# A change to a kernel

A Trainium2 kernel in raw Bass. Each change is traced through the code before it is run; then its result is given, and at the end why.

## The inputs

From the reference program:

~~~python
kernel_name = 'mk_adj_preln_d1_adj_r2_a1c786'
_drawn_inputs = setup_inputs
def setup_inputs(seed: int=0):
    np.random.seed(seed)
    _w = jnp.asarray
    def _rec_inputs():
        import jax
        import jax.numpy as jnp
        _gk = jax.random.key(seed)
        x = -0.0005207 + 1.001 * jax.random.normal(jax.random.fold_in(_gk, 1), (8, 1024, 64), jnp.float32)
        _a = jax.random.bernoulli(jax.random.fold_in(_gk, 2), 0.0078125, (8, 1024, 1024))
        adj = _a.astype(jnp.int32)
        return (x, adj)
    x, adj = _rec_inputs()
    def _L0_gnn_setup():
        import jax, jax.numpy as jnp
        import numpy as np
        B, M, D, H, NBT = (128, 128, 64, 8, 5)
        NEG_SLOPE = 0.2
        key = jax.random.key(seed)
        ks = jax.random.split(key, 10)
        s = 1.0 / np.sqrt(D)
        sp = 1.0 / np.sqrt(D * H)
        return {'atom_embeddings': jax.random.normal(ks[0], (B, M, D), dtype=jnp.float32), 'edges': jax.random.randint(ks[1], (B, M, M), 0, NBT, dtype=jnp.int32), 'Wq': jax.random.normal(ks[2], (D, D * H), dtype=jnp.float32) * s, 'bq': jnp.zeros((D * H,), dtype=jnp.float32), 'Wk': jax.random.normal(ks[3], (D, D * H), dtype=jnp.float32) * s, 'bk': jnp.zeros((D * H,), dtype=jnp.float32), 'Wv': jax.random.normal(ks[4], (D, D * H), dtype=jnp.float32) * s, 'bv': jnp.zeros((D * H,), dtype=jnp.float32), 'edge_bias': jax.random.normal(ks[5], (NBT, H), dtype=jnp.float32) * 0.1, 'Wp': jax.random.normal(ks[6], (D * H, D), dtype=jnp.float32) * sp, 'bp': jnp.zeros((D,), dtype=jnp.float32)}
    _L0_gnn_all = _L0_gnn_setup()
    _L0_gnn_in = {k: v for k, v in _L0_gnn_all.items() if k in ('Wq', 'bq', 'Wk', 'bk', 'Wv', 'bv', 'edge_bias', 'Wp', 'bp')}
    del _L0_gnn_all
    return {'x': x, 'adj': adj, 'L0_gnn_Wq': _L0_gnn_in['Wq'], 'L0_gnn_bq': _L0_gnn_in['bq'], 'L0_gnn_Wk': _L0_gnn_in['Wk'], 'L0_gnn_bk': _L0_gnn_in['bk'], 'L0_gnn_Wv': _L0_gnn_in['Wv'], 'L0_gnn_bv': _L0_gnn_in['bv'], 'L0_gnn_edge_bias': _L0_gnn_in['edge_bias'], 'L0_gnn_Wp': _L0_gnn_in['Wp'], 'L0_gnn_bp': _L0_gnn_in['bp']}
def setup_inputs(seed=0):
    import zlib
    import numpy as np
    out = dict(_drawn_inputs(seed))
    spreads = {'L0_gnn_bq': (0.0, 0.8),
     'L0_gnn_bk': (0.0, 0.8),
     'L0_gnn_bv': (0.0, 0.1),
     'L0_gnn_bp': (0.0, 0.1)}
    factors = {'L0_gnn_edge_bias': 6.929}
    for name, (base, spread) in spreads.items():
        noise = np.random.default_rng([zlib.crc32(name.encode()), seed]).standard_normal(out[name].shape)
        drawn = base * np.exp(spread * noise) if base else spread * noise
        out[name] = jnp.asarray(drawn.astype(out[name].dtype))
    for name, factor in factors.items():
        out[name] = (out[name] * factor).astype(out[name].dtype)
    return out
~~~

## The kernel

This version passes the check below. Parts that the changes do not touch are left out, as marked.

~~~python
from contextlib import ExitStack
import concourse.bass as bass
from concourse import mybir
ALU = mybir.AluOpType
ACT = mybir.ActivationFunctionType
AX_X = mybir.AxisListType.X
F32 = mybir.dt.float32
F32R = mybir.dt.float32r
BF16 = mybir.dt.bfloat16
I32 = mybir.dt.int32
P = 128
NEG = -(2.0 ** 100)
LEAST = -3.0e38
EPS = 1e-5
def preln_graph_attention(nc, x, adj, Wq, bq, Wk, bk, Wv, bv, edge_bias, Wp, bp, out):
    B, M, D = x.shape
    H = edge_bias.shape[1]
    assert (D, H, M % (8 * P)) == (64, 8, 0) and M == 1024
    TILES = B * M // P
    TPG = M // P
# ... lines 21 to 29 stand in the diff
    adj_tiles = adj.rearrange("b (t p) n -> (b t) p n", p=P)
    with ExitStack() as ctx:
        def sb(name, shape, dt=F32):
# ... lines 33 to 44 stand in the diff
        out_const = sb("out_const", [P, D])
# ... lines 46 to 68 stand in the diff
                         for i in range(3))
        bq_col, bk_col, bv_col, bqk = (temp[:, 2816 + 4 * i:2820 + 4 * i] for i in range(4))
        bp_row = temp[0:1, 2832:2896]
        eb_row = temp[0:1, 2896:2904].rearrange("p (c a) -> p a c", a=2)
        ones = temp[:, 2944:3072]
        wp_bv = temp[:, 3072:3328].rearrange("p (c d) -> p c d", c=PAIRS)
        head_const = temp[:, 3328:3336]
        h_doubled = temp[:, 4096:6144].rearrange("p (s t a d) -> p s t a d", s=4, t=MT, a=2)
        row_sum = temp[:, 3392:3456]
        row_var = temp[:, 3456:3520]
        row_std = temp[:, 3520:3584]
        row_rstd = temp[:, 3584:3648]
        u_parts = sb("u_parts", [P, H], F32R)
        bank = [ctx.enter_context(nc.psum_tensor(f"bank{i}", [P, 1024 if i < 2 else 512], F32)) for i in range(6)]
        score_banks = bank[0:2]
        turn_banks = bank[2:4]
        o_bank = bank[4]
        misc = bank[5]
# ... lines 87 to 90 left out
        ones_ready = sem("ones_ready")
# ... lines 92 to 94 left out
        h_ready = sem("h_ready")
# ... lines 96 to 100 left out
        folded = sem("folded")
        h_doubled_ready = sem("h_doubled_ready")
        h_turned = sem("h_turned")
        h_hi = sem("h_hi")
# ... lines 105 to 110 stand in the diff
        v_copied = sem("v_copied")
        q_products = sem("q_products")
        q_hi = sem("q_hi")
# ... lines 114 to 130 stand in the diff
        out_products = sem("out_products")
        res_ready = sem("res_ready")
# ... lines 133 to 140 stand in the diff
            for i in range(2):
                sp.dma_start(x_all[:, 32 * i:32 * i + 32, :], x_tiles[:, 32 * i:32 * i + 32, :]).then_inc(x_in[i], 16)
            for dst, src in ((wq_in, Wq), (wk_in, Wk), (wv_in, Wv),
                             (wp_in, Wp.rearrange("(c p) d -> p c d", p=P))):
                sp.dma_start(dst, src).then_inc(weights_in, 16)
            for dst, src in ((bq_col, bq), (bk_col, bk), (bv_col, bv)):
                with nc.allow_non_contiguous_dma(reason="three vectors of 512"):
                    sp.dma_start(dst, src.rearrange("(c p) -> p c", p=P)).then_inc(weights_in, 16)
            sp.dma_start(bp_row, bp.rearrange("(a d) -> a d", a=1)).then_inc(weights_in, 16)
            sp.dma_start(temp[0:1, 2896:2904], edge_bias[1:2, :]).then_inc(weights_in, 16)
# ... lines 151 to 174 stand in the diff
        def _(pool):
            nc.gpsimd.memset(ident[:, :], 0.0).then_inc(ident_zero, 1)
            pool.wait_ge(ident_zero, 1)
# ... lines 178 to 184 stand in the diff
                pool.nop(nofuse=True)
                nc.gpsimd.tensor_scalar(masks[:, t, :], adj_in[:, t % 2, :], 1.0, 0.0, ALU.min, ALU.max)\
                    .then_inc(clamped, 1)
                pool.wait_ge(clamped, k + 1)
# ... lines 189 to 198 stand in the diff
                    pool.wait_ge(h_turned, k - 3)
# ... lines 200 to 215 stand in the diff
            pe.wait_ge(ident_ready, 1)
            for src, dst, c0 in ((wq_in, turn_banks[0], 0), (wk_in, turn_banks[0], 256), (wv_in, turn_banks[1], 0)):
                for c in range(PAIRS):
                    last = pe.transpose(dst[:, c0 + D * c:c0 + D * c + D], src[:, P * c:P * c + P], ident[0:D, 0:D])
            last.then_inc(w_turned, 1)
            pe.wait_ge(wT_ready, 3)
            pe.wait_ge(ones_ready, 1)
            pe.wait_ge(bias_products, PAIRS + 1)
            for a in range(2):
                rows = slice(D * a, D * a + D)
                first, second = score_banks[a][:, 0:512], score_banks[a][:, 512:1024]
# ... lines 227 to 234 left out
                last = pe.matmul(sums, ones[0:1, :], eb_row[:, a, :], start=False, stop=True)
            last.then_inc(fold_ready, 1)
# ... lines 237 to 239 left out
            pe.matmul(turn_banks[0][:, 0:D], ones[0:1, :], bp_row, start=False, stop=True).then_inc(fold_ready, 1)
            pe.wait_ge(h_ready, 2)
            pe.wait_ge(folded, 6)
            def turn_h(k):
                if k >= 4:
                    pe.wait_ge(h_lo, k - 3)
                pe.wait_ge(h_doubled_ready, 2 * k + 2)
                dst = score_banks[k % 4 // 2][:, 512 * (k % 2):512 * (k % 2) + 512]
                for t in range(MT):
                    last = pe.transpose(dst[:, P * t:P * t + P],
                                        h_doubled[:, k % 4, t].rearrange("p a d -> p (a d)"), ident[:, :])
                last.then_inc(h_turned, 1)
            def beta_block(k):
# ... lines 253 to 345 stand in the diff
                t = slice(32 * i, 32 * i + 32)
                act.wait_ge(ln_step, 2 * i + 2)
                nc.scalar.activation(x_sq[:, t, :], x_all[:, t, :], ACT.Square).then_inc(squares_ready, 1)
# ... lines 349 to 352 left out
            u_hi = u_parts[0:D, :].rearrange("p (c a) -> p a c", a=2)
            for a in range(2):
                nc.scalar.activation(g_hi[:, a], score_banks[a][0:D, 0:256].rearrange("p (c d) -> p c d", d=D),
                                     ACT.Copy, scale=QSCALE).then_inc(hi_weights, 1)
                nc.scalar.activation(u_hi[:, a], score_banks[a][0:D, 256:260], ACT.Copy, scale=QSCALE)\
# ... lines 358 to 420 stand in the diff
                t = slice(32 * i, 32 * i + 32)
                dve.wait_ge(x_in[i], 16)
                nc.vector.tensor_reduce(row_sum[:, t], x_all[:, t, :], AX_X, ALU.add).then_inc(ln_step, 1)
                dve.wait_ge(ln_step, 2 * i + 1)
                nc.vector.scalar_tensor_tensor(x_all[:, t, :], row_sum[:, t].unsqueeze(2).to_broadcast([P, 32, D]),
                                               -1.0 / D, x_all[:, t, :], ALU.mult, ALU.add).then_inc(ln_step, 1)
            dve.wait_ge(squares_ready, 2)
            nc.vector.tensor_reduce(row_sum, x_sq, AX_X, ALU.add).then_inc(bias_products, 1)
            dve.wait_ge(weights_in, 16 * 9)
            dve.wait_ge(bias_products, 1)
            nc.vector.tensor_scalar(row_var, row_sum, 1.0 / D, EPS, ALU.mult, ALU.add).then_inc(ln_step, 1)
# ... lines 432 to 436 left out
            for dst, src in ((wqT, turn_banks[0][:, 0:256]), (wkT, turn_banks[0][:, 256:512]),
                             (wvT, turn_banks[1][:, 0:256])):
                nc.vector.tensor_copy(dst, src.rearrange("p (c d) -> p c d", d=D)).then_inc(wT_ready, 1)
            dve.wait_ge(std_ready, 1)
            nc.vector.reciprocal(row_rstd, row_std).then_inc(ln_step, 1)
            dve.wait_ge(ln_step, 6)
            for i in range(2):
                t = slice(32 * i, 32 * i + 32)
                nc.vector.scalar_tensor_tensor(h_rows[:, t, :], x_all[:, t, :], 0.0,
                                               row_rstd[:, t].unsqueeze(2).to_broadcast([P, 32, D]),
                                               ALU.max, ALU.mult).then_inc(h_ready, 1)
# ... lines 448 to 452 left out
            for a in range(2):
                rows = slice(D * a, D * a + D)
                first, second = score_banks[a][:, 0:512], score_banks[a][:, 512:1024]
                nc.vector.scalar_tensor_tensor(g_lo[:, a], first[0:D, 0:256].rearrange("p (c d) -> p c d", d=D),
                                               QSCALE, g_hi[:, a].bitcast(F32), ALU.mult, ALU.subtract)
                nc.vector.scalar_tensor_tensor(u_lo[:, a], first[0:D, 256:260], QSCALE, u_hi[:, a].bitcast(F32),
                                               ALU.mult, ALU.subtract).then_inc(folded, 1)
                nc.vector.tensor_copy(vp[rows, :, :], second[rows, 0:256].rearrange("p (c d) -> p c d", d=D))
                nc.vector.tensor_scalar(q_bias[rows, :], second[rows, 256:260], QSCALE, None, ALU.mult)\
                    .then_inc(folded, 1)
                nc.vector.tensor_copy(head_const.rearrange("p (c a) -> p a c", a=2)[:, a],
                                      (o_bank, misc)[a][:, 0:PAIRS])
# ... lines 465 to 471 stand in the diff
            for k in range(2 * B):
                last = nc.vector.tensor_tensor(beta[:, 32 * k:32 * k + 32].rearrange("p (h t) -> p h t", h=H),
# ... lines 474 to 551 stand in the diff
    import numpy as _np
    import concourse.bacc as _bacc
    from concourse import mybir as _mybir
# ... lines 555 to 557 left out
    for name in _INS:
        a = _np.ascontiguousarray(inputs[name])
        arrays[f"in_{name}_dram"] = a
        args.append(nc.dram_tensor(f"in_{name}_dram", a.shape, _mybir.dt.from_np(a.dtype), kind="ExternalInput").ap())
# ... lines 562 to 566 left out
~~~

## The check

Each version is built for the chip and then run in the instruction-level simulator with its race detector on. The run must end, and the outputs must be finite and agree with the reference within bounds. A version can fail by a data race, a semaphore race, a deadlock, NaN or inf, wrong values, a read of memory that it has not written, or a refusal by the build. The simulator fills memory that was never written with NaN and refuses most reads of bytes that still belong to an earlier tile.

## Change 1, to the kernel above

~~~diff
--- before.py
+++ after.py
@@ -21,9 +21,12 @@
     MT = TPG // 2
     BLK = MT * P
     PAIRS = H // 2
-    GPB = 2 * H
-    LAG = 3
+    UNITS = 2 * H * MT
     QSCALE = 1.0 / 8.0
+    RELU, Y, TURN, EXP = 3, 4, 5, 6
+    PV, O_COPY, DEN, DEN_INV, ROWS, NORM, PAIR, PROJECT, FINAL = 15, 22, 21, 22, 23, 24, 25, 26, 27
+    QT = 5
+    K0 = 20
     x_tiles = x.rearrange("b (t p) d -> p (b t) d", p=P)
     x_blocks = x.rearrange("b (k t p) d -> (b k) p t d", p=P, t=MT)
     out_blocks = out.rearrange("b (k t p) d -> (b k) p t d", p=P, t=MT)
@@ -33,12 +36,12 @@
             return ctx.enter_context(nc.sbuf_tensor(name, shape, dt))
         def sem(name):
             return ctx.enter_context(nc.semaphore(name))
-        h_twice_hi = sb("h_twice_hi", [P, B * M], F32R)
-        h_twice_lo = sb("h_twice_lo", [P, B * M], F32R)
-        h_rows = sb("h_rows", [P, TILES, D])
-        v_ones = sb("v_ones", [P, TPG, D + 1])
-        beta = sb("beta", [P, 4 * TILES * 2])
-        beta_quarter = sb("beta_quarter", [P, 4 * TILES * 2])
+        h_twice_hi = sb("h_twice_hi", [P, 2 * M], F32R)
+        h_twice_lo = sb("h_twice_lo", [P, 2 * M], F32R)
+        v_next = sb("v_next", [P, TPG, D])
+        v_now = sb("v_now", [P, TPG, D])
+        ones_col = sb("ones_col", [P, 1])
+        beta = sb("beta", [P, B * UNITS])
         g_parts = sb("g_parts", [P, H * D], F32R)
         q_bias = sb("q_bias", [P, PAIRS])
         vp = sb("vp", [P, PAIRS, D])
@@ -46,23 +49,29 @@
         ident = sb("ident", [P, P])
         w = sb("w", [P, 8, M])
         r = sb("r", [P, 2, M])
-        pt = sb("pt", [P, 2, TPG, BLK])
+        pt = sb("pt", [P, 2, 2, TPG, BLK])
+        sum4 = sb("sum4", [P, TPG // 2, BLK])
+        sum2 = sb("sum2", [P, TPG // 4, BLK])
+        sum1 = sb("sum1", [P, 2, BLK])
         masks = sb("masks", [P, TPG, M], BF16)
         adj_in = sb("adj_in", [P, 2, M], I32)
-        qt = sb("qt", [P, 2, BLK], F32R)
-        o_copy = sb("o_copy", [D + 1, BLK])
-        o_norm = sb("o_norm", [P, MT, 2, D])
+        qt = sb("qt", [P, 2, 2, BLK], F32R)
+        o_copy = sb("o_copy", [P, BLK])
+        o_norm = sb("o_norm", [P, MT, 2 * D])
         o_turned = sb("o_turned", [P, PAIRS, BLK])
         x_res = sb("x_res", [P, 2, MT, D])
         out_rows = sb("out_rows", [P, 2, MT, D])
         wmax = sb("wmax", [P, 2, MT])
-        vmax = sb("vmax", [P, MT])
-        vmax_leaky = sb("vmax_leaky", [P, MT])
-        shift = sb("shift", [P, MT])
-        den_inv = sb("den_inv", [P, MT])
+        shift_neg = sb("shift_neg", [P, MT])
+        shift = sb("shift", [P, 2, MT])
+        den_inv = sb("den_inv", [P, MT * 2])
+        h_store = nc.dram_tensor("h_store", (P, TILES, D), F32, kind="Internal").ap()
+        hi_store = nc.dram_tensor("hi_store", (P, B * M), F32, kind="Internal").ap()
+        lo_store = nc.dram_tensor("lo_store", (P, B * M), F32, kind="Internal").ap()
         x_all = w[:, 0:4, :].rearrange("p s (t d) -> p (s t) d", d=D)
         x_sq = w[:, 4:8, :].rearrange("p s (t d) -> p (s t) d", d=D)
-        temp = pt[:, :, :, :].rearrange("p s t m -> p (s t m)")
+        temp = pt[:, :, :, :, :].rearrange("p s a t m -> p (s a t m)")
+        h_rows = temp[:, 8192:12288].rearrange("p (t d) -> p t d", d=D)
         wq_in, wk_in, wv_in = (temp[0:D, 512 * i:512 * i + 512] for i in range(3))
         wp_in = temp[:, 1536:1792].rearrange("p (c d) -> p c d", c=PAIRS)
         wqT, wkT, wvT = (temp[:, 2048 + 256 * i:2304 + 256 * i].rearrange("p (c d) -> p c d", c=PAIRS)
@@ -105,6 +114,10 @@
         h_lo = sem("h_lo")
         beta_products = sem("beta_products")
         beta_ready = sem("beta_ready")
+        h_stored = sem("h_stored")
+        parts_stored = [sem(f"parts_stored{i}") for i in range(4)]
+        parts_in = sem("parts_in")
+        v_in = sem("v_in")
         adj_landed = [sem(f"adj_landed{i}") for i in range(2)]
         clamped = sem("clamped")
         masks_ready = sem("masks_ready")
@@ -114,17 +127,19 @@
         q_lo = sem("q_lo")
         scores_ready = sem("scores_ready")
         scores_taken = sem("scores_taken")
-        vmax_ready = sem("vmax_ready")
-        leaky_ready = sem("leaky_ready")
+        neg_ready = sem("neg_ready")
         shift_ready = sem("shift_ready")
         relu_ready = sem("relu_ready")
         y_ready = sem("y_ready")
         y_turned = sem("y_turned")
         probs_ready = sem("probs_ready")
+        pair_sums = sem("pair_sums")
+        key_sums = sem("key_sums")
         pv_done = sem("pv_done")
         o_copied = sem("o_copied")
+        den_products = sem("den_products")
+        den_ready = sem("den_ready")
         o_rows = sem("o_rows")
-        den_ready = sem("den_ready")
         o_normed = sem("o_normed")
         pair_turned = sem("pair_turned")
         pair_copied = sem("pair_copied")
@@ -133,8 +148,10 @@
         out_ready = sem("out_ready")
         x_res_in = [sem(f"x_res_in{i}") for i in range(2)]
         out_done = [sem(f"out_done{i}") for i in range(2)]
-        def graph_of(b, g):
-            return (b, g) if g < GPB else ((b + 1) % B, g - GPB)
+        def graph_of(b, k):
+            return (b, k) if k < UNITS else ((b + 1) % B, k - UNITS)
+        def later(count, least=1):
+            return not isinstance(count, int) or count >= least
         block = ctx.enter_context(nc.Block())
         @block.sync
         def _(sp):
@@ -151,24 +168,56 @@
             for half in range(2):
                 sp.dma_start(x_res[:, half], x_blocks[half]).then_inc(x_res_in[half], 16)
             def load_adj(b, src_b, t):
-                k = TPG * b + t
-                if not isinstance(k, int) or k >= 2:
-                    sp.wait_ge(masks_ready, k - 1)
+                i = TPG * b + t
+                if later(i, 2):
+                    sp.wait_ge(masks_ready, i - 1)
                 sp.dma_start(adj_in[:, t % 2, :], adj_tiles[bass.ds(TPG * src_b + t, 1)].rearrange("a p n -> (a p) n"))\
                     .then_inc(adj_landed[t % 2], 16)
-            for t in range(TPG):
+            def load_parts(slot, src_b):
+                for dst, src in ((h_twice_hi, hi_store), (h_twice_lo, lo_store)):
+                    sp.dma_start(dst[:, bass.ds(M * slot, M)].bitcast(F32), src[:, bass.ds(M * src_b, M)]).then_inc(parts_in, 16)
+            def load_v(src_b):
+                sp.dma_start(v_next[:, :, :], h_store[:, bass.ds(TPG * src_b, TPG), :]).then_inc(v_in, 16)
+            for t in range(2):
+                load_adj(0, 0, t)
+            sp.wait_ge(h_ready, 2)
+            sp.dma_start(h_store, h_rows).then_inc(h_stored, 16)
+            for k in range(2 * B):
+                sp.wait_ge(h_lo, k + 1)
+                sp.dma_start(hi_store[:, BLK * k:BLK * k + BLK], h_twice_hi[:, BLK * (k % 4):BLK * (k % 4) + BLK].bitcast(F32))\
+                    .then_inc(parts_stored[k % 4], 16)
+                sp.dma_start(lo_store[:, BLK * k:BLK * k + BLK], h_twice_lo[:, BLK * (k % 4):BLK * (k % 4) + BLK].bitcast(F32))\
+                    .then_inc(parts_stored[k % 4], 16)
+            sp.wait_ge(h_stored, 16)
+            load_v(0)
+            for i in range(4):
+                sp.wait_ge(parts_stored[i], 32 * 2 * B // 4)
+            sp.wait_ge(beta_products, 2 * B)
+            load_parts(0, 0)
+            for t in range(2, TPG):
                 load_adj(0, 0, t)
             with sp.Fori(0, B) as b:
                 nxt = (b + 1) % B
                 for half in range(2):
-                    for t in range(MT * half, MT * half + MT):
-                        load_adj(b + 1, nxt, t)
+                    load_adj(b + 1, nxt, MT * half)
+                    load_adj(b + 1, nxt, MT * half + 1)
+                    if half == 0:
+                        sp.wait_ge(scores_ready, UNITS * b + 1)
+                        load_parts(nxt % 2, nxt)
+                        sp.wait_ge(v_copied, b + 1)
+                        load_v(nxt)
+                        load_adj(b + 1, nxt, 2)
+                        load_adj(b + 1, nxt, 3)
                     sp.wait_ge(out_ready, 2 * b + half + 1)
                     sp.dma_start(out_blocks[bass.ds(2 * b + half, 1)].rearrange("a p t d -> p (a t) d"),
                                  out_rows[:, half]).then_inc(out_done[half], 16)
                     sp.wait_ge(out_done[half], 16 * b + 16)
                     sp.dma_start(x_res[:, half], x_blocks[bass.ds(2 * nxt + half, 1)]
                                  .rearrange("a p t d -> p (a t) d")).then_inc(x_res_in[half], 16)
+                    if half == 0:
+                        continue
+                    load_adj(b + 1, nxt, 6)
+                    load_adj(b + 1, nxt, 7)
             for half in range(2):
                 sp.wait_ge(x_res_in[half], 16 * (B + 1))
         @block.gpsimd
@@ -178,7 +227,7 @@
             nc.gpsimd.affine_select(out=ident[:, :], in_=ident[:, :], compare_op=ALU.not_equal, fill=1.0, base=0,
                                     pattern=[[-1, P]], channel_multiplier=1).then_inc(ident_ready, 1)
             nc.gpsimd.memset(ones, 1.0).then_inc(ones_ready, 1)
-            nc.gpsimd.memset(v_ones[:, :, D:D + 1], 1.0).then_inc(ones_ready, 1)
+            nc.gpsimd.memset(ones_col[:, :], 1.0).then_inc(ones_ready, 1)
             def make_mask(b, t):
                 k = TPG * b + t
                 pool.wait_ge(adj_landed[t % 2], 16 * (MT * b + t // 2 + 1))
@@ -189,10 +238,20 @@
                 pool.nop(nofuse=True)
                 nc.gpsimd.tensor_scalar(masks[:, t, :], masks[:, t, :], -1.0, -NEG, ALU.add, ALU.mult)\
                     .then_inc(masks_ready, 1)
-            def copy_v(src_b):
-                nc.gpsimd.tensor_copy(v_ones[:, :, 0:D], h_rows[:, bass.ds(TPG * src_b, TPG), :]).then_inc(v_copied, 1)
-            for t in range(TPG):
-                make_mask(0, t)
+            def copy_v(b):
+                pool.wait_ge(v_in, 16 * b + 16)
+                nc.gpsimd.tensor_copy(v_now[:, :, :], v_next[:, :, :]).then_inc(v_copied, 1)
+            def sum_keys(b, p, a):
+                i = 2 * (PAIRS * 2 * b + p) + a
+                probs = pt[:, p % 2, a, :, :]
+                pool.wait_ge(probs_ready, 2 * MT * i + 2 * MT)
+                nc.gpsimd.tensor_tensor(sum4[:, :, :], probs[:, 0:4, :], probs[:, 4:8, :], ALU.add).then_inc(pair_sums, 1)
+                pool.wait_ge(pair_sums, 2 * i + 1)
+                nc.gpsimd.tensor_tensor(sum2[:, :, :], sum4[:, 0:2, :], sum4[:, 2:4, :], ALU.add).then_inc(pair_sums, 1)
+                if later(i, 2):
+                    pool.wait_ge(den_products, i // 2 if isinstance(i, int) else PAIRS * 2 * b + p)
+                pool.wait_ge(pair_sums, 2 * i + 2)
+                nc.gpsimd.tensor_tensor(sum1[:, a, :], sum2[:, 0, :], sum2[:, 1, :], ALU.add).then_inc(key_sums, 1)
             for k in range(2 * B):
                 pool.wait_ge(h_ready, k // B + 1)
                 if k >= 4:
@@ -200,16 +259,22 @@
                 for a in range(2):
                     nc.gpsimd.tensor_copy(h_doubled[:, k % 4, :, a, :], h_rows[:, MT * k:MT * k + MT, :])\
                         .then_inc(h_doubled_ready, 1)
+            for t in range(TPG):
+                make_mask(0, t)
             copy_v(0)
             with pool.Fori(0, B) as b:
-                pool.wait_ge(scores_taken, 64 * b + 32)
-                for t in range(MT):
-                    make_mask(b + 1, t)
-                pool.wait_ge(scores_taken, 64 * b + 64)
+                for p in range(2 * PAIRS):
+                    sum_keys(b, p, 0)
+                    if p in (4, 5):
+                        pool.wait_ge(scores_taken, UNITS * b + UNITS // 2)
+                        make_mask(b + 1, 2 * (p - 4))
+                        make_mask(b + 1, 2 * (p - 4) + 1)
+                    sum_keys(b, p, 1)
+                pool.wait_ge(scores_taken, UNITS * b + UNITS)
                 for t in range(MT, TPG):
                     make_mask(b + 1, t)
-                pool.wait_ge(pv_done, GPB * b + GPB)
-                copy_v((b + 1) % B)
+                pool.wait_ge(pv_done, 2 * PAIRS * (b + 1))
+                copy_v(b + 1)
         @block.tensor
         def _(pe):
             pe.wait_ge(weights_in, 16 * 9)
@@ -253,93 +318,115 @@
                 pe.wait_ge(h_lo, k + 1)
                 for t in range(MT * k, MT * k + MT):
                     dst = turn_banks[1][:, H * t:H * t + H]
-                    pe.matmul(dst, h_twice_hi[:, P * t:P * t + P], u_parts[:, :], start=True, stop=False)
-                    last = pe.matmul(dst, h_twice_lo[:, P * t:P * t + P], u_parts[:, :], start=False, stop=True)
+                    rows = slice(P * (t % 16), P * (t % 16) + P)
+                    pe.matmul(dst, h_twice_hi[:, rows], u_parts[:, :], start=True, stop=False)
+                    last = pe.matmul(dst, h_twice_lo[:, rows], u_parts[:, :], start=False, stop=True)
                 last.then_inc(beta_products, 1)
             for k in range(2 * B + 2):
                 if k < 2 * B:
                     turn_h(k)
                 if k >= 2:
                     beta_block(k - 2)
-            pe.wait_ge(beta_ready, 2 * B + 1)
-            def scores(b, g, mt):
-                u = 4 * (GPB * b + g) + mt
-                gb, gg = graph_of(b, g)
-                pe.wait_ge(q_lo, GPB * b + g + 1)
-                if not isinstance(u, int) or u >= 2:
+            pe.wait_ge(beta_ready, 2 * B)
+            def scores(b, k):
+                u = UNITS * b + k
+                gb, kk = graph_of(b, k)
+                p, a, mt = kk // 8, kk // MT % 2, kk % MT
+                if kk == 0:
+                    pe.wait_ge(parts_in, 32 * (b + k // UNITS) + 32)
+                if kk % MT == 0:
+                    pe.wait_ge(q_lo, 4 * PAIRS * b + k // MT + 1)
+                if later(u, 2):
                     pe.wait_ge(scores_taken, u - 1)
                 for j in range(2):
-                    dst = score_banks[mt % 2][:, 512 * j:512 * j + 512]
-                    stat = qt[:, g % 2, P * mt:P * mt + P]
-                    pe.matmul(dst, stat, h_twice_hi[:, bass.ds(M * gb + 512 * j, 512)], start=True, stop=False)
-                    last = pe.matmul(dst, stat, h_twice_lo[:, bass.ds(M * gb + 512 * j, 512)], start=False, stop=True)
+                    dst = score_banks[k % 2][:, 512 * j:512 * j + 512]
+                    stat = qt[:, p % 2, a, P * mt:P * mt + P]
+                    keys = bass.ds(M * (gb % 2) + 512 * j, 512)
+                    pe.matmul(dst, stat, h_twice_hi[:, keys], start=True, stop=False)
+                    last = pe.matmul(dst, stat, h_twice_lo[:, keys], start=False, stop=True)
                 last.then_inc(scores_ready, 1)
-            def project_q(b, g):
-                gb, gg = graph_of(b, g)
-                half, c = gg // H, gg % H // 2
-                for n, part in enumerate((h_twice_hi, h_twice_lo)):
+            def project_q(b, k):
+                gb, kk = graph_of(b, k)
+                half, c = kk // (UNITS // 2), kk // 8 % PAIRS
+                if kk == 0:
+                    pe.wait_ge(parts_in, 32 * (b + k // UNITS) + 32)
+                for i, part in enumerate((h_twice_hi, h_twice_lo)):
                     last = pe.matmul(misc[:, :], g_parts[:, P * c:P * c + P],
-                                     part[:, bass.ds(M * gb + BLK * half, BLK)], start=(n == 0), stop=(n == 1))
+                                     part[:, bass.ds(M * (gb % 2) + BLK * half, BLK)], start=(i == 0), stop=(i == 1))
                 last.then_inc(q_products, 1)
-            def step(b, g, mt):
-                n = GPB * b + g
-                scores(b, g + (mt == MT - 1), (mt + 1) % MT)
-                if g >= 1:
-                    u = 4 * (n - 1) + mt
-                    pe.wait_ge(y_ready, u + 1)
-                    for j in range(2):
-                        if not isinstance(u, int) or u >= 1:
-                            pe.wait_ge(probs_ready, 2 * (u - 1) + j + 1)
-                        for t in range(MT):
-                            last = pe.transpose(turn_banks[j][:, P * t:P * t + P],
-                                                w[:, 4 * ((g - 1) % 2) + mt, P * (MT * j + t):P * (MT * j + t) + P],
-                                                ident[:, :])
-                        last.then_inc(y_turned, 1)
-                if g >= 2 and mt >= 1:
-                    if mt == 1:
-                        pe.wait_ge(probs_ready, 8 * (n - 2) + 8)
-                        if not isinstance(n, int) or n >= 3:
-                            pe.wait_ge(o_copied, n - 2)
-                        if g % GPB == 2:
-                            pe.wait_ge(v_copied, b + (g == GPB + 2) + 1)
-                    for t in ((0, 1), (2, 3, 4), (5, 6, 7))[mt - 1]:
-                        last = pe.matmul(o_bank[0:D + 1, :], v_ones[:, t, :], pt[:, g % 2, t, :],
-                                         start=(t == 0), stop=(t == TPG - 1))
-                    if mt == MT - 1:
+            def turn_y(b, k):
+                u = UNITS * b + k
+                pe.wait_ge(y_ready, u + 1)
+                for j in range(2):
+                    if later(u, 1):
+                        pe.wait_ge(probs_ready, 2 * (u - 1) + j + 1)
+                    for t in range(MT):
+                        last = pe.transpose(turn_banks[j][:, P * t:P * t + P],
+                                            w[:, k % 8, P * (MT * j + t):P * (MT * j + t) + P], ident[:, :])
+                    last.then_inc(y_turned, 1)
+            def step(b, k):
+                pairs = 2 * PAIRS * b
+                scores(b, k + 1)
+                if k >= TURN:
+                    turn_y(b, k - TURN)
+                since = k - PV
+                if since >= 0 and since % 8 < 7:
+                    p, s = since // 8, since % 8
+                    if s == 0:
+                        pe.wait_ge(probs_ready, 16 * (pairs + p) + 16)
+                        if later(pairs + p, 1):
+                            pe.wait_ge(o_copied, pairs + p)
+                        if p % (2 * PAIRS) == 0:
+                            pe.wait_ge(v_copied, b + p // (2 * PAIRS) + 1)
+                    for t in ((0, 1) if s == 0 else (s + 1,)):
+                        for a in range(2):
+                            last = pe.matmul(o_bank[D * a:D * a + D, :], v_now[:, t, :], pt[:, p % 2, a, t, :],
+                                             start=(t == 0), stop=(t == TPG - 1))
+                    if s == 6:
                         last.then_inc(pv_done, 1)
-                if g >= LAG and mt == 0:
-                    pe.wait_ge(o_copied, n - 2)
-                    pe.wait_ge(q_lo, n + 1 if g % 2 else n + 2)
+                if k >= PAIR and (k - PAIR) % 8 == 0:
+                    pe.wait_ge(o_normed, pairs + (k - PAIR) // 8 + 1)
                     for t in range(MT):
-                        last = pe.transpose(misc[:, (D + 1) * t:(D + 1) * t + D + 1], o_copy[:, P * t:P * t + P],
-                                            ident[0:D + 1, 0:D + 1])
-                    last.then_inc(o_rows, 1)
-                if g % 2 == 1 and mt == 1:
-                    if g >= LAG:
-                        pe.wait_ge(o_normed, n - 2)
-                    project_q(b, g + 1)
-                if g % 2 == 0 and g >= LAG and mt == 1:
-                    pe.wait_ge(o_normed, n - 2)
-                    for t in range(MT):
-                        last = pe.transpose(misc[:, P * t:P * t + P], o_norm[:, t, :, :].rearrange("p a d -> p (a d)"),
-                                            ident[:, :])
+                        last = pe.transpose(misc[:, P * t:P * t + P], o_norm[:, t, :], ident[:, :])
                     last.then_inc(pair_turned, 1)
-                if g in (GPB // 2 + 2, GPB + 2) and mt == 2:
-                    pe.wait_ge(pair_copied, H * b + (g - 2) // 2)
+                if k >= PROJECT and (k - PROJECT) % 32 == 24:
+                    pe.wait_ge(pair_copied, pairs + (k - PROJECT) // 8 + 1)
                     for t in range(MT):
                         for c in range(PAIRS):
                             last = pe.matmul(misc[:, D * t:D * t + D], o_turned[:, c, P * t:P * t + P], vp[:, c, :],
                                              start=(c == 0), stop=(c == PAIRS - 1))
                     last.then_inc(out_products, 1)
+                if (k + QT) % 8 == 0:
+                    done = (k + QT) // 8 - 4
+                    if k - PAIR >= 0:
+                        pe.wait_ge(pair_copied, pairs + done + 1)
+                    if k - PROJECT >= 24:
+                        pe.wait_ge(out_ready, 2 * b + (k - PROJECT + 8) // 32)
+                    project_q(b, k + QT)
+                if k >= DEN and (k - DEN) % 8 == 0:
+                    p = (k - DEN) // 8
+                    pe.wait_ge(key_sums, 2 * (pairs + p) + 2)
+                    pe.wait_ge(q_lo, 2 * (pairs + (k + QT) // 8) + 2)
+                    for t in range(MT):
+                        for a in range(2):
+                            last = pe.matmul(misc[:, 2 * t + a:2 * t + a + 1], sum1[:, a, P * t:P * t + P], ones_col[:, :],
+                                             start=True, stop=True)
+                    last.then_inc(den_products, 1)
+                if k >= ROWS and (k - ROWS) % 8 == 0:
+                    p = (k - ROWS) // 8
+                    pe.wait_ge(o_copied, pairs + p + 1)
+                    pe.wait_ge(den_ready, pairs + p + 1)
+                    for t in range(MT):
+                        last = pe.transpose(misc[:, P * t:P * t + P], o_copy[:, P * t:P * t + P], ident[:, :])
+                    last.then_inc(o_rows, 1)
+            pe.wait_ge(parts_in, 32)
             project_q(0, 0)
-            scores(0, 0, 0)
-            for g in range(LAG):
-                for mt in range(MT):
-                    step(0, g, mt)
+            scores(0, 0)
+            for k in range(K0):
+                step(0, k)
             with pe.Fori(0, B) as b:
-                for g in range(LAG, LAG + GPB):
-                    for mt in range(MT):
-                        step(b, g, mt)
+                for k in range(K0, K0 + UNITS):
+                    step(b, k)
         @block.scalar
         def _(act):
             for i in range(2):
@@ -358,63 +445,66 @@
                     .then_inc(hi_weights, 1)
             for k in range(2 * B):
                 act.wait_ge(h_turned, k + 1)
-                nc.scalar.activation(h_twice_hi[:, BLK * k:BLK * k + BLK],
+                if k >= 4:
+                    act.wait_ge(parts_stored[k % 4], 32 * (k // 4))
+                    act.wait_ge(beta_products, k - 3)
+                nc.scalar.activation(h_twice_hi[:, BLK * (k % 4):BLK * (k % 4) + BLK],
                                      score_banks[k % 4 // 2][:, 512 * (k % 2):512 * (k % 2) + 512], ACT.Copy)\
                     .then_inc(h_hi, 1)
-            def q_hi_part(b, g, a):
-                n = GPB * b + g
-                gb, gg = graph_of(b, g)
-                c = gg % H // 2
-                act.wait_ge(q_products, (GPB // 2) * b + g // 2 + 1)
-                if not isinstance(n, int) or n >= 2:
-                    act.wait_ge(scores_ready, 4 * (n - 2 + a) + 4)
-                rows = slice(D * a, D * a + D)
-                nc.scalar.activation(qt[0:D, a, :], misc[rows, :], ACT.Identity, bias=q_bias[rows, c:c + 1])\
-                    .then_inc(q_hi, 1)
-            def step(b, g, mt):
-                n = GPB * b + g
-                if g >= 1:
-                    u = 4 * (n - 1) + mt
-                    gb, gg = graph_of(b, g - 1)
-                    if not isinstance(u, int) or u >= 2:
-                        act.wait_ge(y_ready, u - 1)
-                    act.wait_ge(scores_taken, u + 1)
-                    nc.scalar.activation(r[:, mt % 2, :], w[:, 4 * ((g - 1) % 2) + mt, :], ACT.Relu,
-                                         bias=beta[:, bass.ds(4 * (GPB * gb + gg) + mt, 1)], scale=4.0)\
-                        .then_inc(relu_ready, 1)
-                ge, me = (g - 1, mt - 1) if mt else (g - 2, MT - 1)
-                if ge >= 0:
-                    ne = GPB * b + ge
-                    u = 4 * ne + me
-                    if me == 0 and (not isinstance(ne, int) or ne >= 2):
-                        act.wait_ge(pv_done, ne - 1)
-                    for j in range(2):
-                        act.wait_ge(y_turned, 2 * u + j + 1)
-                        nc.scalar.activation(pt[:, ge % 2, MT * j:MT * j + MT, P * me:P * me + P],
-                                             turn_banks[j][:, :].rearrange("p (t m) -> p t m", t=MT),
-                                             ACT.Exp, scale=0.8).then_inc(probs_ready, 1)
-                if g % 2 == 1 and mt in (1, 3):
-                    q_hi_part(b, g + 1, mt // 2)
-                if g >= LAG and mt == 0:
-                    act.wait_ge(pv_done, n - 2)
-                    if not isinstance(n, int) or n >= 4:
-                        act.wait_ge(o_rows, n - 3)
-                    nc.scalar.activation(o_copy[:, :], o_bank[0:D + 1, :], ACT.Copy).then_inc(o_copied, 1)
-                if g % 2 == 0 and g >= LAG and mt == 1:
-                    c = (g - 4) // 2 % PAIRS
-                    act.wait_ge(pair_turned, (GPB // 2) * b + (g - 2) // 2)
-                    nc.scalar.activation(o_turned[:, c, :], misc[:, :], ACT.Copy).then_inc(pair_copied, 1)
-            for a in range(2):
-                if a == 0:
-                    act.wait_ge(folded, 6)
-                q_hi_part(0, 0, a)
-            for g in range(LAG):
-                for mt in range(MT):
-                    step(0, g, mt)
+            def q_hi_parts(b, k):
+                gb, kk = graph_of(b, k)
+                c = kk // 8 % PAIRS
+                act.wait_ge(q_products, 2 * PAIRS * b + k // 8 + 1)
+                for a in range(2):
+                    rows = slice(D * a, D * a + D)
+                    nc.scalar.activation(qt[0:D, kk // 8 % 2, a, :], misc[rows, :], ACT.Identity,
+                                         bias=q_bias[rows, c:c + 1]).then_inc(q_hi, 1)
+            def relu(b, k):
+                u = UNITS * b + k
+                gb, kk = graph_of(b, k)
+                if later(u, 2):
+                    act.wait_ge(y_ready, u - 1)
+                act.wait_ge(scores_taken, u + 1)
+                nc.scalar.activation(r[:, k % 2, :], w[:, k % 8, :], ACT.Relu,
+                                     bias=beta[:, bass.ds(UNITS * gb + kk, 1)], scale=4.0).then_inc(relu_ready, 1)
+            def exp(b, k):
+                u = UNITS * b + k
+                p, a, mt = k // 8, k // MT % 2, k % MT
+                if k % 8 == 0 and later(2 * PAIRS * b + p, 2):
+                    act.wait_ge(pv_done, 2 * PAIRS * b + p - 1)
+                    act.wait_ge(key_sums, 2 * (2 * PAIRS * b + p - 1))
+                for j in range(2):
+                    act.wait_ge(y_turned, 2 * u + j + 1)
+                    nc.scalar.activation(pt[:, p % 2, a, MT * j:MT * j + MT, P * mt:P * mt + P],
+                                         turn_banks[j][:, :].rearrange("p (t m) -> p t m", t=MT),
+                                         ACT.Exp, scale=0.8).then_inc(probs_ready, 1)
+            def step(b, k):
+                pairs = 2 * PAIRS * b
+                if k >= RELU:
+                    relu(b, k - RELU)
+                if k >= EXP:
+                    exp(b, k - EXP)
+                if (k - 1 + QT) % 8 == 0:
+                    q_hi_parts(b, k - 1 + QT)
+                if k >= O_COPY and (k - O_COPY) % 8 == 0:
+                    p = (k - O_COPY) // 8
+                    act.wait_ge(pv_done, pairs + p + 1)
+                    if later(pairs + p, 1):
+                        act.wait_ge(o_rows, pairs + p)
+                    nc.scalar.activation(o_copy[:, :], o_bank[:, :], ACT.Copy).then_inc(o_copied, 1)
+                if k >= PAIR and (k - PAIR) % 8 == 0:
+                    p = (k - PAIR) // 8
+                    act.wait_ge(pair_turned, pairs + p + 1)
+                    if p % PAIRS == 0 and later(2 * b + p // PAIRS, 1):
+                        act.wait_ge(out_products, 2 * b + p // PAIRS)
+                    nc.scalar.activation(o_turned[:, p % PAIRS, :], misc[:, :], ACT.Copy).then_inc(pair_copied, 1)
+            act.wait_ge(folded, 6)
+            q_hi_parts(0, 0)
+            for k in range(K0):
+                step(0, k)
             with act.Fori(0, B) as b:
-                for g in range(LAG, LAG + GPB):
-                    for mt in range(MT):
-                        step(b, g, mt)
+                for k in range(K0, K0 + UNITS):
+                    step(b, k)
         @block.vector
         def _(dve):
             for i in range(2):
@@ -465,7 +555,7 @@
             nc.vector.tensor_copy(out_const[:, :], turn_banks[0][:, 0:D]).then_inc(folded, 2)
             for k in range(2 * B):
                 dve.wait_ge(h_hi, k + 1)
-                cols = slice(BLK * k, BLK * k + BLK)
+                cols = slice(BLK * (k % 4), BLK * (k % 4) + BLK)
                 nc.vector.tensor_tensor(h_twice_lo[:, cols], score_banks[k % 4 // 2][:, 512 * (k % 2):512 * (k % 2) + 512],
                                         h_twice_hi[:, cols].bitcast(F32), ALU.subtract).then_inc(h_lo, 1)
             dve.wait_ge(beta_products, 2 * B)
@@ -474,78 +564,84 @@
                                                turn_banks[1][:, 32 * k:32 * k + 32].rearrange("p (t h) -> p h t", h=H),
                                                head_const.unsqueeze(2).to_broadcast([P, H, MT]), ALU.add)
                 last.then_inc(beta_ready, 1)
-            dve.wait_ge(beta_ready, 2 * B)
-            nc.vector.tensor_scalar(beta_quarter[:, :], beta[:, :], 0.25, None, ALU.mult).then_inc(beta_ready, 1)
-            def q_lo_part(b, g, a):
-                gb, gg = graph_of(b, g)
-                c = gg % H // 2
-                rows = slice(D * a, D * a + D)
-                dve.wait_ge(q_hi, GPB * b + g + a + 1)
-                nc.vector.scalar_tensor_tensor(qt[D:P, a, :], misc[rows, :], q_bias[rows, c:c + 1],
-                                               qt[0:D, a, :].bitcast(F32), ALU.add, ALU.subtract).then_inc(q_lo, 1)
-            def step(b, g, mt):
-                n = GPB * b + g
-                u = 4 * n + mt
-                gb, gg = graph_of(b, g)
-                half = gg // H
-                if gg % H == 0:
-                    dve.wait_ge(masks_ready, TPG * (b + g // GPB) + MT * half + mt + 1)
-                if not isinstance(n, int) or n >= 2:
+            def q_lo_parts(b, k):
+                gb, kk = graph_of(b, k)
+                c = kk // 8 % PAIRS
+                for a in range(2):
+                    rows = slice(D * a, D * a + D)
+                    dve.wait_ge(q_hi, 2 * (2 * PAIRS * b + k // 8) + a + 1)
+                    nc.vector.scalar_tensor_tensor(qt[D:P, kk // 8 % 2, a, :], misc[rows, :], q_bias[rows, c:c + 1],
+                                                   qt[0:D, kk // 8 % 2, a, :].bitcast(F32), ALU.add, ALU.subtract)\
+                        .then_inc(q_lo, 1)
+            def take_scores(b, k):
+                u = UNITS * b + k
+                gb, kk = graph_of(b, k)
+                t = MT * (kk // (UNITS // 2)) + kk % MT
+                if kk % (UNITS // 2) < MT:
+                    dve.wait_ge(masks_ready, TPG * (b + k // UNITS) + t + 1)
+                if later(u, 8):
                     dve.wait_ge(y_turned, 2 * (u - 8) + 2)
                 dve.wait_ge(scores_ready, u + 1)
                 dve.nop(nofuse=True)
-                nc.vector.tensor_tensor_reduce(w[:, 4 * (g % 2) + mt, :], score_banks[mt % 2][:, :],
-                                               masks[:, MT * half + mt, :], 0.25, LEAST, ALU.add, ALU.max,
-                                               wmax[:, g % 2, mt:mt + 1]).then_inc(scores_taken, 1)
-                if g >= 1:
-                    gb, gg = graph_of(b, g - 1)
-                    if mt == 0:
-                        cols = bass.ds(4 * (GPB * gb + gg), MT)
-                        dve.wait_ge(scores_taken, 4 * n)
-                        nc.vector.scalar_tensor_tensor(vmax[:, :], wmax[:, (g - 1) % 2, :], 4.0, beta[:, cols],
-                                                       ALU.mult, ALU.add).then_inc(vmax_ready, 1)
-                        dve.wait_ge(vmax_ready, n)
-                        nc.vector.scalar_tensor_tensor(vmax_leaky[:, :], vmax[:, :], 5.0, vmax[:, :],
-                                                       ALU.mult, ALU.max).then_inc(leaky_ready, 1)
-                        dve.wait_ge(leaky_ready, n)
-                        if not isinstance(n, int) or n >= 2:
-                            dve.wait_ge(y_ready, 4 * (n - 1))
-                        nc.vector.scalar_tensor_tensor(shift[:, :], vmax_leaky[:, :], -0.25, beta_quarter[:, cols],
-                                                       ALU.mult, ALU.add).then_inc(shift_ready, 1)
+                nc.vector.tensor_tensor_reduce(w[:, k % 8, :], score_banks[k % 2][:, :], masks[:, t, :], 0.25, LEAST,
+                                               ALU.add, ALU.max, wmax[:, k // MT % 2, k % MT:k % MT + 1])\
+                    .then_inc(scores_taken, 1)
+            def step(b, k):
+                pairs = 2 * PAIRS * b
+                g = k // MT - 1
+                n = UNITS // MT * b + g
+                if k % MT == 0 and k >= MT:
+                    gb, kk = graph_of(b, k - MT)
+                    dve.wait_ge(scores_taken, MT * n + MT)
+                    if later(n, 1):
                         dve.wait_ge(shift_ready, n)
-                    dve.wait_ge(relu_ready, 4 * (n - 1) + mt + 1)
-                    y = w[:, 4 * ((g - 1) % 2) + mt, :]
-                    nc.vector.scalar_tensor_tensor(y, y, shift[:, mt:mt + 1], r[:, mt % 2, :], ALU.add, ALU.add)\
-                        .then_inc(y_ready, 1)
-                if g >= LAG and mt == 0:
-                    rows = misc[:, 0:(D + 1) * MT].rearrange("p (t d) -> p t d", t=MT)
-                    dve.wait_ge(o_rows, n - 2)
-                    nc.vector.reciprocal(den_inv[:, :].unsqueeze(2), rows[:, :, D:D + 1]).then_inc(den_ready, 1)
-                    dve.wait_ge(den_ready, n - 2)
-                    nc.vector.tensor_tensor(o_norm[:, :, (g - LAG) % 2, :], rows[:, :, 0:D],
-                                            den_inv[:, :].unsqueeze(2).to_broadcast([P, MT, D]), ALU.mult)\
+                    nc.vector.scalar_tensor_tensor(shift_neg[:, :], wmax[:, g % 2, :], -5.0,
+                                                   beta[:, bass.ds(UNITS * gb + kk, MT)], ALU.mult, ALU.subtract)\
+                        .then_inc(neg_ready, 1)
+                take_scores(b, k)
+                if k % MT == 0 and k >= MT:
+                    dve.wait_ge(neg_ready, n + 1)
+                    nc.vector.scalar_tensor_tensor(shift[:, g % 2, :], wmax[:, g % 2, :], -1.0, shift_neg[:, :],
+                                                   ALU.mult, ALU.min).then_inc(shift_ready, 1)
+                if k >= Y:
+                    ky = k - Y
+                    dve.wait_ge(relu_ready, UNITS * b + ky + 1)
+                    if ky % MT == 0:
+                        dve.wait_ge(shift_ready, n + 1)
+                    y = w[:, ky % 8, :]
+                    nc.vector.scalar_tensor_tensor(y, y, shift[:, ky // MT % 2, ky % MT:ky % MT + 1], r[:, ky % 2, :],
+                                                   ALU.add, ALU.add).then_inc(y_ready, 1)
+                if (k - 1 + QT) % 8 == 0:
+                    q_lo_parts(b, k - 1 + QT)
+                if k >= DEN_INV and (k - DEN_INV) % 8 == 0:
+                    dve.wait_ge(den_products, pairs + (k - DEN_INV) // 8 + 1)
+                    nc.vector.reciprocal(den_inv[:, :], misc[:, 0:2 * MT]).then_inc(den_ready, 1)
+                if k >= NORM and (k - NORM) % 8 == 0:
+                    p = (k - NORM) // 8
+                    dve.wait_ge(den_ready, pairs + p + 1)
+                    dve.wait_ge(o_rows, pairs + p + 1)
+                    nc.vector.tensor_tensor(o_norm[:, :, :].rearrange("p t (a d) -> p (t a) d", a=2),
+                                            misc[:, :].rearrange("p (i d) -> p i d", d=D),
+                                            den_inv[:, :].unsqueeze(2).to_broadcast([P, 2 * MT, D]), ALU.mult)\
                         .then_inc(o_normed, 1)
-                if g % 2 == 1 and mt in (1, 3):
-                    q_lo_part(b, g + 1, mt // 2)
-                if g in (GPB // 2 + 2, GPB + 2) and mt == 3:
-                    half = g // GPB
+                if k >= FINAL - 2 and (k - FINAL + 2) % 32 == 24:
+                    half = (k - FINAL + 2) // 32
                     dve.wait_ge(x_res_in[half], 16 * b + 16)
                     nc.vector.tensor_tensor(x_res[:, half], x_res[:, half],
                                             out_const[:, :].unsqueeze(1).to_broadcast([P, MT, D]), ALU.add)\
                         .then_inc(res_ready, 1)
+                if k >= FINAL and (k - FINAL) % 32 == 24:
+                    half = (k - FINAL) // 32
                     dve.wait_ge(res_ready, 2 * b + half + 1)
                     dve.wait_ge(out_products, 2 * b + half + 1)
                     nc.vector.tensor_tensor(out_rows[:, half], misc[:, 0:D * MT].rearrange("p (t d) -> p t d", t=MT),
                                             x_res[:, half], ALU.add).then_inc(out_ready, 1)
-            for a in range(2):
-                q_lo_part(0, 0, a)
-            for g in range(LAG):
-                for mt in range(MT):
-                    step(0, g, mt)
+            q_lo_parts(0, 0)
+            for k in range(K0):
+                step(0, k)
             with dve.Fori(0, B) as b:
-                for g in range(LAG, LAG + GPB):
-                    for mt in range(MT):
-                        step(b, g, mt)
+                for k in range(K0, K0 + UNITS):
+                    step(b, k)
 _INS = ["x", "adj", "L0_gnn_Wq", "L0_gnn_bq", "L0_gnn_Wk", "L0_gnn_bk", "L0_gnn_Wv", "L0_gnn_bv",
         "L0_gnn_edge_bias", "L0_gnn_Wp", "L0_gnn_bp"]
 def kernel(**inputs):
~~~

### Trace

1. Hunks in order.
 - Constants: `UNITS = 64`; RELU, Y, TURN, EXP = 3, 4, 5, 6; the PV..FINAL stage offsets; `K0 = 20`.
 - Buffers: `h_twice_*` shrink to 2·M columns; `v_next`, `v_now`, `ones_col`, `sum4/2/1`, doubled `pt` and `qt`, `shift_neg`; three DRAM stores; `h_rows` moves into `temp`.
 - Semaphores: `h_stored`, `parts_stored[4]`, `parts_in`, `v_in`, `pair_sums`, `key_sums`, `den_products`, `neg_ready`.
 - SP: stores, `load_parts`, `load_v`, new order of `load_adj`.
 - Pool: `sum_keys`, masks split over p = 4, 5 and the tail, `copy_v` last.
 - PE: unit-wise `step`, two-head PV into `o_bank`, denominators in `misc`.
 - ACT and DVE: the same unit-wise schedule.

2. Space. The large tensors in bytes per partition: pt 65536, w 32768, masks 16384, h_twice pair 16384, and 8192 each for r, sum4, adj_in, qt and o_turned. With every smaller printed tensor the sum is about 198.6 KB, against the 208 KiB (212992) that the Trainium skill's SBUF page leaves on trn2. PSUM is unchanged at 8 banks. This fits.

3. `h_rows` is `temp[:, 8192:12288]`, aliasing `pt[:, 1]`. Could exp overwrite it too early? The first write there is unit 8. It follows scores, which wait on `parts_in`, which SP loads only after `sp.wait_ge(h_stored, 16)`. Pool's reads of `h_rows` go through `h_doubled_ready` to PE. Closed.

4. The `h_twice` ring. ACT at k = 4 waits `parts_stored[0]` >= 32 and `beta_products` >= 1. SP stores block 0 after `h_lo` >= 1; PE runs `beta_block(0)` in its loop trip k = 2. Both precede, so there is no cycle, and both DMAs of a slot are counted in full. In the main loop slot `nxt % 2` is reloaded after `scores_ready` >= 64b+1, when the previous graph's scores are finished. Closed.

5. PV output. `o_bank[D * a:D * a + D, :]` holds two groups in one bank, on partitions 0-63 and 64-127. A starting matmul clears bits per bank and written quadrant (the Trainium skill's PSUM page), so the groups do not clear each other. Operands are SBUF fp32 and N = 512. Legal.

6. `misc` over one period: project_q at k≡3, q_hi/q_lo at 4, DEN at 5 (waits `q_lo`), DEN_INV at 6, ROWS at 7 (waits `den_ready`), NORM at 8, PAIR at 10 (waits `o_normed`), then project_q at 11 (waits `pair_copied`). At k = 51 and 83 PROJECT comes first and project_q waits `out_ready` 2b+1 or 2b+2: (24+8)//32 = 1, (56+8)//32 = 2. Closed.

7. `pt` reuse. exp of unit 8p (ACT step 8p+6) waits `pv_done` >= p-1, given by PE step 15+8(p-2)+6 = 8p+5. In that step `turn_y` handles unit 8p and needs exp only of unit 8p-1. No cycle. `key_sums` >= 2(p-1) covers the Pool reads; Pool's `sum1` waits `den_products` from PE step 8p-3 for pair p-2. Closed.

8. Pool `sum4`/`sum2`: each consumer waits `pair_sums` 2i+1 or 2i+2. `sum1` is rewritten after `den_products` >= 8b+p, which is every earlier pair. Closed.

9. Mask and adjacency order, iteration b = 0. SP in the half loop: half 0 loads t = 0, 1, then parts, v, t = 2, 3, waits `out_ready` 1; half 1 loads t = 4, 5, then `sp.wait_ge(out_ready, 2 * b + half + 1)` = 2, stores, waits `out_done`, reloads `x_res`, and only then runs `load_adj(b + 1, nxt, 6)` and 7.
 The first half: load 2 waits `masks_ready` 9, load 3 waits 10. Pool makes those masks at p = 4 after scores_taken 32, and masks 2, 3 at p = 5. `out_ready` 1 comes from DVE step 51. Loads 4 and 5 wait 11 and 12, met by the masks of p = 5. This half flows.

10. Pool's tail: `pool.wait_ge(scores_taken, UNITS * b + UNITS)`, then masks 4 to 7, then `pv_done`, then `copy_v(b + 1)`. Does mask 6 need load 6? `make_mask(1, 6)` waits `adj_landed[0]` >= 16·(4+3+1) = 128. Slot 0 loads are t = 0, 2, 4, 6 in the prologue (64) and t = 0, 2, 4 in iteration 0 (48), total 112. Only load 6 brings 128. So Pool stops at mask 6 until SP passes `out_ready` 2, and `copy_v(1)` stands behind it.

11. Who gives `out_ready` 2? DVE increments it at `k >= FINAL and (k - FINAL) % 32 == 24`: k = 51, then k = 83. The second waits `out_products` 2, which PE gives at `(k - PROJECT) % 32 == 24`, again k = 51 and 83. So PE must reach step 83 of iteration 0.

12. Can PE reach it? The loop covers k = 20..83. At k = 79, `since` = 64, p = 8, s = 0: `if p % (2 * PAIRS) == 0: pe.wait_ge(v_copied, b + p // (2 * PAIRS) + 1)`, which is `v_copied` >= 2. The increments of `v_copied` are one from `copy_v(0)` and one from `copy_v(1)`, the latter at the end of Pool's iteration 0. The wait sits ahead of every later PE instruction, steps 80 to 83 included.
 The cycle:
 - PE step 79 waits for Pool's `copy_v(1)`.
 - Pool stands at mask 6, waiting for SP's load 6.
 - SP waits `out_ready` 2.
 - DVE step 83 waits for PE step 83.

13. Could another path break it? `copy_v` itself needs only `v_in` 32 (SP loaded v early in half 0) and `pv_done` 8 (PE step 77), both available, but Pool's program order puts it after masks 6 and 7. Masks 4 and 5 use loads already issued. `load_adj` 6 has no second issuer. No data or timing changes these counts.

14. Remaining places. v: SP reloads `v_next` after `v_copied` b+1, correct. `qt` is rewritten after `q_products`, issued behind the old pair's scores. `w` rewriting waits `y_turned`; `r` waits `y_ready`. `x_res` and `out_rows` go through `out_done` and `x_res_in`. `o_turned` at p%4 == 0 waits `out_products`. `shift_neg` waits `shift_ready`. None fails before step 79.

15. Weighing. No earlier race or illegal operand appears in the printed lines. The four-engine cycle in the first main-loop iteration is certain on every schedule: the loads of adjacency tiles 6 and 7 stand behind the second half's output, while the V copy needed to reach that output stands behind masks 6 and 7. The forecast is a deadlock.

Verdict before the run: it deadlocks (chance of passing: 3 in 100).

### Result

The version deadlocked.

~~~text
DeadlockException: Deadlock detected!
simulate(): machine quiescent with 23 timeline(s) still parked — deadlock:
  Core 0: PE waits for PL, PL waits for SP, SP waits for DVE, DVE waits for PE.
  The program has branches, so an instruction said to be still to come may never run.
  Core 0: PE is stuck at I-3429 (Matmult, kernel.py:383): v_copied (Sem133) is 1 and must be >= 2. PL I-841 (TensorCopy, kernel.py:243) would add 1, but comes 11 instructions after I-820, where PL is stuck.
  Core 0: PL is stuck at I-820 (EventSemaphore, just before kernel.py:235): adj_landed0 (Sem129) is 112 and must be >= 128. SP I-158 (DMACopy, kernel.py:174) adds 16 on each pass of its loop, and SP is stuck in that loop at I-6664; 3 more instructions would add to it.
  Core 0: SP is stuck at I-6664 (FusedRegOps, just before kernel.py:212):
~~~

## Trying a fix

Trace step 12 found this: PE parks with `v_copied` 1 of 2, and Pool with `adj_landed0` 112 of 128, behind SP and DVE. A repair must free one edge. `copy_v(b + 1)` needs nothing from masks 4 to 7, so it can go before them.

~~~diff
--- before.py
+++ after.py
@@ -271,9 +271,9 @@
                         make_mask(b + 1, 2 * (p - 4) + 1)
                     sum_keys(b, p, 1)
+                pool.wait_ge(pv_done, 2 * PAIRS * (b + 1))
+                copy_v(b + 1)
                 pool.wait_ge(scores_taken, UNITS * b + UNITS)
                 for t in range(MT, TPG):
                     make_mask(b + 1, t)
-                pool.wait_ge(pv_done, 2 * PAIRS * (b + 1))
-                copy_v(b + 1)
         @block.tensor
         def _(pe):
~~~

PE step 77 gives `pv_done` 8, `v_in` 32 comes from half 0, and the copy frees step 79. Steps 80 to 83 need no later mask, so `out_ready` 2 releases loads 6 and 7. Masks 4 to 7 are next read at unit 32 of the next graph. All waits keep their counts and no space is added. The remaining risk is a race or wrong values in code that the deadlock hid. Chance of passing: 87 in 100.

The patched version passed the check.

The pass confirms that copying V ahead of masks 4 to 7 cures the deadlock; the patched version was not run on a chip. `copy_v(b + 1)` keeps its `v_in` and `pv_done` waits. Given up: in iteration 0 masks 4 and 5 stood behind `sum_keys(b, 7, 1)` and the wait for `scores_taken` 64, and now they also stand behind `pv_done` 8 and the copy. Loads 6 and 7 stay behind the output; issuing them before its wait would also break the cycle.

## Why change 1 failed

An engine's waits run in its program order, so a wait also holds back later work that does not need it. Before the change, SP issued all four adjacency loads of the second half before that half's output wait, so Pool's late V copy never depended on that output.

A chip would hang too (not run): these are the program's own waits, and the Trainium skill's hang page lists unsatisfiable semaphore waits as a cause of hangs.

The trace in hindsight. The forecast of a deadlock was right, by the real cause, which steps 10 to 12 found; step 10 holds. Steps 6, 11 and 12 misplace PE's work. `PROJECT` is 26, so `(k - PROJECT) % 32 == 24` is met at PE steps 50 and 82, not 51 and 83: `out_products` 2 comes from PE step 82, and DVE step 83 waits for that step. Step 82 also stands behind the wait at step 79, so the cycle is the same. In step 6, PAIR falls at 9, not 10, since `PAIR` is 25, and the two quotients are (25+8)//32 = 1 and (57+8)//32 = 2, so the counts that it gives for `out_ready` stay right. Step 13 had already named the order that the patch changes: the copy's own needs were met, and only Pool's program order held it back.

The patched version keeps the buffer aliases, the `h_twice` ring and the `o_bank` grouping of steps 3 to 8, and the check reports nothing there; that says nothing about a chip. No step of the cycle rested on left-out lines.

To carry over. When a DMA queue's loads are reordered around an output wait, count the landing semaphore up to the last load in front of that wait, and check whether the output itself needs work that the consumer of those loads queues behind the later ones.
